# A change to a kernel

A Trainium2 kernel in Tile for eight cores. Each change is traced through the code before it is run; then its result is given, and at the end why.

## The inputs

From the reference program:

~~~python
kernel_name = 'mk_recurrent_d2_jaxref_r8_0ba7a1'
~~~

The reference program's inputs, by name, type and shape, before any split over the cores:

~~~text
L0_attn_x: bfloat16 [4, 256, 512]
L0_attn_wq: bfloat16 [512, 512]
L0_attn_wk: bfloat16 [512, 512]
L0_attn_wv: bfloat16 [512, 512]
L0_attn_wo: bfloat16 [512, 512]
L0_ffn_gate_w: bfloat16 [8, 512]
L0_ffn_gate_b: bfloat16 [8]
L0_ffn_expert_w: bfloat16 [8, 512, 512]
L0_ffn_expert_b: bfloat16 [8, 512]
L1_attn_w_qkv: bfloat16 [768, 512]
L1_attn_b_qkv: bfloat16 [768]
L1_attn_w_dense: bfloat16 [512, 512]
L1_attn_b_dense: bfloat16 [512]
L1_ffn_router_w: bfloat16 [4, 512]
L1_ffn_A: bfloat16 [4, 16, 512]
L1_ffn_B: bfloat16 [4, 512, 16]
~~~

## The kernel

This version passes the check below.

~~~python
import numpy as np
import ml_dtypes
import concourse.bass as bass
from concourse import mybir
from concourse.libnrt import (
    PhysicalAddress,
    get_dma_mask_from_physical,
    logical_to_physical_core_id,
)
F32 = mybir.dt.float32
BF = mybir.dt.bfloat16
H = mybir.dt.float16
U32 = mybir.dt.uint32
ALU = mybir.AluOpType
ACTF = mybir.ActivationFunctionType
AX = mybir.AxisListType
NEG = -1.0e30
EPS = 1e-5
def input_shard_spec():
    return {
        "L0_attn_x": (("core_a", "core_b"), None, None),
        "L0_attn_wq": ("hbm", None),
        "L0_attn_wk": ("hbm", None),
        "L0_attn_wv": ("hbm", None),
        "L1_attn_w_qkv": ("hbm", None),
        "L1_attn_b_qkv": ("hbm",),
    }
def _tables():
    p = np.arange(128)
    th = np.arange(256).astype(np.float32)
    inv = (1.0 / np.float32(1e6) ** (np.arange(0, 16, 2, dtype=np.float32) / np.float32(16))).astype(np.float32)
    fr = (th[:, None] * inv[None, :]).astype(np.float32)
    emb = np.concatenate([fr, fr], -1)
    c1, s1 = np.cos(emb), np.sin(emb)
    s1 = np.concatenate([-s1[:, :8], s1[:, 8:]], -1)
    c0, s0 = np.cos(th), np.sin(th)
    tab = np.zeros((128, 80), np.float32)
    for b in range(2):
        r = p + 128 * b
        tab[:, 3 * b], tab[:, 3 * b + 1], tab[:, 3 * b + 2] = c0[r], s0[r], -s0[r]
        tab[:, 16 + 16 * b : 32 + 16 * b] = c1[r]
        tab[:, 48 + 16 * b : 64 + 16 * b] = s1[r]
    cst = np.zeros((128, 520 + 1024), np.float32)
    cst[:, 0:128] = np.eye(128)
    cst[:, 256:384] = np.where(p[None, :] > p[:, None], NEG, 0)
    cst[:, 384:512] = np.where(p[:, None] > p[None, :], NEG, 0)
    cst[:, 512:520] = np.arange(8)[None, :]
    for i in range(4):
        src = 32 * ((p // 32 + i) % 4) + p % 32
        cst[:, 520 + 128 * i : 648 + 128 * i] = cst[src, 256:384]
        cst[:, 1032 + 128 * i : 1160 + 128 * i] = cst[src, 384:512]
    return tab, cst.astype(ml_dtypes.bfloat16)
def _pair_target(arm):
    me = arm.logical
    rank = me % 8
    dst = me - rank + (rank ^ 1)
    ps, pd = _phys(arm, me), _phys(arm, dst)
    return PhysicalAddress.from_phys(pd), get_dma_mask_from_physical(ps, pd)
def _phys(arm, logical):
    return logical_to_physical_core_id(logical, arm.node_id_4, trn_type="TRN2")
def _to_zero(arm, rank):
    me = arm.logical - arm.logical % 8 + rank
    ps, pd = _phys(arm, me), _phys(arm, arm.logical - arm.logical % 8)
    return PhysicalAddress.from_phys(pd), get_dma_mask_from_physical(ps, pd)
def kernel(tc, ins, outs):
    nc = tc.nc
    v, s, g, te, sy = nc.vector, nc.scalar, nc.gpsimd, nc.tensor, nc.sync
    tab_np, cst_np = _tables()
    tab_d = nc.inline_tensor(tab_np, name="tab_d")
    cst_d = nc.inline_tensor(cst_np, name="cst_d")
    idh_d = nc.inline_tensor(np.eye(128, dtype=np.float16), name="idh_d")
    x = ins["L0_attn_x"]
    out = outs[0]
    groups = [list(range(8))]
    ENG = mybir.EngineType
    with (
        tc.sbuf_pool(name="one", bufs=1) as one,
        tc.sbuf_pool(name="wk", bufs=2) as wk,
        tc.psum_pool(name="psA", bufs=7) as psA,
        tc.psum_pool(name="psB", bufs=1) as psB,
    ):
        xt = [one.tile([128, 512], BF, name=f"x{b}") for b in range(2)]
        sy.dma_start(out=xt[0][:], in_=x[0, 0:128, :])
        s.dma_start(out=xt[1][:], in_=x[0, 128:256, :])
        half = s.partition_id() % 2
        xo_ = one.tile([128, 512], BF, name="xown")
        s.dma_start(out=xo_[:], in_=x[0, bass.ds(half * 128, 128), :])
        cst = one.tile([128, 1544], BF, name="cst")
        idh = one.tile([128, 128], H, name="idh")
        sy.dma_start(out=idh[:], in_=idh_d[:, :])
        warm = one.tile([128, 1], F32, name="warm")
        g.memset(warm[:], 0.0)
        s.activation(warm[:], warm[:], ACTF.Tanh)
        tab = one.tile([128, 80], F32, name="tab")
        s.dma_start(out=tab[:], in_=tab_d[:, :])
        s.dma_start(out=cst[:], in_=cst_d[:, :])
        def wT(name, src, rows):
            t = one.tile([128, 4, rows], BF, name=name)
            sy.dma_start_transpose(out=t[:], in_=src)
            return t
        def wN(name, src):
            n = src.shape[0] // 128
            t = one.tile([128, n, 512], BF, name=name)
            sy.dma_start(out=t[:], in_=src.rearrange("(o p) c -> p o c", p=128))
            return t
        gw = one.tile([12, 512], BF, name="gw")
        gb = one.tile([128, 8], BF, name="gb")
        eb = one.tile([8, 512], BF, name="eb")
        bq = one.tile([1, 384], BF, name="bq")
        bd = one.tile([1, 512], BF, name="bd")
        bn = one.tile([128, 4, 4, 16], BF, name="bn")
        s.dma_start(out=gw[0:8, :], in_=ins["L0_ffn_gate_w"][:, :])
        s.dma_start(out=gw[8:12, :], in_=ins["L1_ffn_router_w"][:, :])
        s.dma_start(out=gb[:], in_=ins["L0_ffn_gate_b"][:].unsqueeze(0).to_broadcast([128, 8]))
        wkT = wT("wkT", ins["L0_attn_wk"][:, :], 256)
        wqT = wT("wqT", ins["L0_attn_wq"][:, :], 256)
        wvT = wT("wvT", ins["L0_attn_wv"][:, :], 256)
        ewT = []
        for e in range(8):
            ewT.append(wT(f"ewT{e}", ins["L0_ffn_expert_w"][e, :, :], 512))
            if e == 0:
                sy.dma_start(out=eb[:], in_=ins["L0_ffn_expert_b"][:, :])
        woT = wT("woT", ins["L0_attn_wo"][:, :], 512)
        wqkvT = wT("wqkvT", ins["L1_attn_w_qkv"][:, :], 384)
        aT = wT("aT", ins["L1_ffn_A"][:, :, :].flatten_outer_dims(), 64)
        sy.dma_start(out=bq[:], in_=ins["L1_attn_b_qkv"][:].unsqueeze(0))
        wdn = wN("wdn", ins["L1_attn_w_dense"][:, :])
        sy.dma_start(out=bd[:], in_=ins["L1_attn_b_dense"][:].unsqueeze(0))
        for e in range(4):
            sy.dma_start(out=bn[:, :, e, :], in_=ins["L1_ffn_B"][e, :, :].rearrange("(o p) r -> p o r", p=128))
        idb = cst[:, 0:128]
        triS2, triS, triT = cst[:, 128:384], cst[:, 256:384], cst[:, 384:512]
        ms = tc.manual_schedule(engines={ENG.PE, ENG.DVE, ENG.Activation, ENG.Pool})
        ms.__enter__()
        onesb = one.tile([128, 128], BF, name="onesb")
        g.memset(onesb[:], 1.0)
        kpads, qpads = [], []
        for i, val in enumerate((-4.0, -16.0)):
            kp = one.tile([128, 2, 16, 32], H, name=f"kp{i}")
            qp = one.tile([128, 2, 16, 32], H, name=f"qp{i}")
            kpads.append(kp)
            qpads.append(qp)
        ev = [one.tile([128, 7, 256], BF, name=f"ev{i}") for i in range(2)]
        def pads(i):
            g.memset(kpads[i][:], 0.0)
            g.memset(kpads[i][:, :, :, 16:17], (-4.0, -16.0)[i])
            g.memset(qpads[i][:], 0.0)
        pads(0)
        mhalf = one.tile([128, 1], F32, name="mhalf")
        v.memset(mhalf[:], -0.5)
        def rstd(mv, name):
            rs = one.tile([128, 1], F32, name="rs" + name)
            ve = wk.tile([128, 1], F32, name="ve")
            v.tensor_scalar(ve[:], mv[:, 1:2], EPS, None, op0=ALU.add)
            g.tensor_tensor(rs[:], ve[:], mhalf[:], op=ALU.pow)
            return rs
        def layernorm(src, name):
            st = wk.tile([128, 6], F32, name="st")
            mv = one.tile([128, 2], F32, name="mv" + name)
            v.bn_stats(st[:], src)
            v.bn_aggr(mv[:], st[:])
            return mv, rstd(mv, name)
        def normed(src, mv, rs, name):
            xn = one.tile([128, 512], H, name="xn" + name)
            v.tensor_scalar(xn[:], src, mv[:, 0:1], rs[:], op0=ALU.subtract, op1=ALU.mult)
            return xn
        def transpose4(dst, src, copy):
            ps = psA.tile([128, 4, 128], H, name="psa")
            for c in range(4):
                te.transpose(ps[:, c, :], src[:, c * 128 : (c + 1) * 128], idh[:])
            copy(dst, ps[:])
        def vcopy(d, a):
            v.tensor_copy(d, a)
        def scopy(d, a):
            s.activation(d, a, ACTF.Copy)
        xnT = one.tile([128, 4, 2, 128], H, name="xnT")
        mv_a, rs_a = layernorm(xt[0][:], "00")
        st1 = wk.tile([128, 6], F32, name="st")
        v.bn_stats(st1[:], xt[1][:])
        xn_a = normed(xt[0][:], mv_a, rs_a, "00")
        mv_b = one.tile([128, 2], F32, name="mv01")
        v.bn_aggr(mv_b[:], st1[:])
        rs_b = rstd(mv_b, "01")
        transpose4(xnT[:, :, 0, :], xn_a[:], vcopy)
        xn_b = normed(xt[1][:], mv_b, rs_b, "01")
        transpose4(xnT[:, :, 1, :], xn_b[:], vcopy)
        va0 = one.tile([128, 2, 16, 17], H, name="va0")
        g.memset(va0[:, :, :, 16:17], 1.0)
        va1 = one.tile([128, 2, 4, 17], H, name="va1")
        g.memset(va1[:, :, :, 16:17], 1.0)
        iota8 = one.tile([128, 8], F32, name="iota8")
        g.tensor_copy(iota8[:], cst[:, 512:520])
        for t in ev:
            g.memset(t[:], 0.0)
        def proj(w, b):
            ps = psA.tile([128, 256], F32, name="psa")
            for c in range(4):
                te.matmul(ps[:], lhsT=xnT[:, c, b, :], rhs=w[:, c, :], start=c == 0, stop=c == 3)
            return ps
        def rope0(ps, b, pad, between):
            pv = ps[:].rearrange("p (h n t) -> p h n t", n=8, t=2)
            a = wk.tile([128, 16, 8, 2], F32, name="ra")
            s.activation(a[:], pv, ACTF.Copy, scale=tab[:, 3 * b : 3 * b + 1])
            o = pad[:, b, :, 0:16].rearrange("p h (n t) -> p h n t", t=2)
            v.scalar_tensor_tensor(o[:, :, :, 0], pv[:, :, :, 1], tab[:, 3 * b + 2 : 3 * b + 3], a[:, :, :, 0], op0=ALU.mult, op1=ALU.add)
            between()
            v.scalar_tensor_tensor(o[:, :, :, 1], pv[:, :, :, 0], tab[:, 3 * b + 1 : 3 * b + 2], a[:, :, :, 1], op0=ALU.mult, op1=ALU.add)
            between()
        def turn(dst, pad, b, scale, copy):
            ps = psA.tile([128, 4, 128], H, name="psa")
            for c in range(4):
                te.transpose(ps[:, c, :], pad[:, b, 4 * c : 4 * c + 4, :].rearrange("p h r -> p (h r)"), idh[:])
            if copy is s:
                s.activation(dst[:, :, b, :], ps[:], ACTF.Copy, scale=scale)
            else:
                v.tensor_scalar(dst[:, :, b, :], ps[:], scale, None, op0=ALU.mult)
        gT = one.tile([128, 4, 12], BF, name="gT")
        xTo = one.tile([128, 4, 128], BF, name="xTo")
        def top(lg):
            m8 = wk.tile([128, 8], F32, name="m8")
            i8 = wk.tile([128, 8], U32, name="i8")
            f8 = wk.tile([128, 8], F32, name="f8")
            v.max(m8[:], lg)
            yield
            v.max_index(i8[:], m8[:], lg)
            yield
            v.tensor_copy(f8[:], i8[:])
            yield
            tops.append((m8, f8))
        tops = []
        oh = one.tile([128, 8], BF, name="oh")
        psls = []
        def gate_steps():
            st = wk.tile([128, 6], F32, name="st")
            mv0 = one.tile([128, 2], F32, name="mvown")
            v.bn_stats(st[:], xo_[:])
            yield
            v.bn_aggr(mv0[:], st[:])
            yield
            rs0 = rstd(mv0, "own")
            yield
            psl = psls[0]
            t8 = wk.tile([128, 8], F32, name="t8")
            v.tensor_scalar(t8[:], psl[:, 1, :], mv0[:, 0:1], None, op0=ALU.mult)
            yield
            lg = wk.tile([128, 8], F32, name="lg")
            v.tensor_tensor(lg[:], psl[:, 0, :], t8[:], op=ALU.subtract)
            yield
            v.scalar_tensor_tensor(lg[:], lg[:], rs0[:], gb[:], op0=ALU.mult, op1=ALU.add)
            yield
            yield from top(lg[:])
            v.tensor_scalar(oh[:], iota8[:], tops[0][1][:, 0:1], None, op0=ALU.is_equal)
            yield
        gate = gate_steps()
        def gstep():
            next(gate, 0)
        def nop():
            pass
        kT0 = one.tile([128, 4, 2, 128], H, name="kT0")
        qT0 = one.tile([128, 4, 2, 128], H, name="qT0")
        pk0 = proj(wkT, 0)
        rope0(pk0, 0, kpads[0], nop)
        pq0 = proj(wqT, 0)
        rope0(pq0, 0, qpads[0], nop)
        psg = psB.tile([128, 4, 12], BF, name="psb")
        for c in range(4):
            te.transpose(psg[:, c, :], gw[:, c * 128 : (c + 1) * 128], cst[0:12, 0:12])
        scopy(gT[:], psg[:])
        turn(kT0, kpads[0], 0, 1.0, s)
        pk1 = proj(wkT, 1)
        psx = psB.tile([128, 4, 128], BF, name="psb")
        for c in range(4):
            te.transpose(psx[:, c, :], xo_[:, c * 128 : (c + 1) * 128], idb)
        turn(qT0, qpads[0], 0, 0.25, v)
        rope0(pk1, 1, kpads[0], nop)
        scopy(xTo[:], psx[:])
        pq1 = proj(wqT, 1)
        for _ in range(3):
            gstep()
        psl = psB.tile([128, 2, 8], F32, name="psb")
        psls.append(psl)
        for c in range(4):
            te.matmul(psl[:, 1, :], lhsT=onesb[:], rhs=gT[:, c, 0:8], start=c == 0, stop=c == 3)
        for c in range(4):
            te.matmul(psl[:, 0, :], lhsT=xTo[:, c, :], rhs=gT[:, c, 0:8], start=c == 0, stop=c == 3, skip_group_check=True)
        rope0(pq1, 1, qpads[0], gstep)
        def vproj():
            ps = psB.tile([128, 2, 256], F32, name="psb")
            for b in range(2):
                for c in range(4):
                    te.matmul(ps[:, b, :], lhsT=xnT[:, c, b, :], rhs=wvT[:, c, :], start=c == 0, stop=c == 3, skip_group_check=True)
            scopy(va0[:, :, :, 0:16], ps[:].rearrange("p b (h d) -> p b h d", d=16))
        rows = [slice(32 * i, 32 * i + 32) for i in range(4)]
        class attention:
            def __init__(self, name, kT, qT, qpad, scale, va_of):
                self.kT, self.qT, self.qpad, self.scale, self.va = kT, qT, qpad, scale, va_of
                self.ctx = one.tile([128, 2, 256], H, name="ctx" + name)
                self.ctxT = one.tile([128, 2, 2, 128], H, name="ctxT" + name)
                self.qTm = one.tile([128, 4, 2, 128], H, name="qTm" + name)
                self.p0, self.p1 = [None] * 4, {}
            def quad(self, n=4):
                return [psA.tile([128, 2, 2, 128], F32, name="psa") for _ in range(n)]
            def mask(self, ps, tri, part):
                off = 520 if tri is triS else 1032
                for i in range(4):
                    for r in range(4):
                        c = (r + i) % 4
                        d = ps[i][rows[c], :, :, :].rearrange("p a b k -> p (a b) k") if part is None else ps[i][rows[c], :, part, :]
                        t = cst[rows[r], off + 128 * i : off + 128 * i + 128].unsqueeze(1).to_broadcast([32, d.shape[1], 128])
                        te.matmul(d, lhsT=idb[rows[r], 32 * r : 32 * r + 32], rhs=t, start=True, stop=False, skip_group_check=True, tile_position=(32 * r, 32 * c))
            def pre(self):
                self.ps0 = self.quad()
                self.mask(self.ps0, triS, None)
            def s_b0(self, f, mid):
                ps = self.ps0
                for c in range(4):
                    for gg in range(4):
                        te.matmul(ps[gg][:, c // 2, c % 2, :], lhsT=self.qT[rows[gg], c, 0, :], rhs=self.kT[rows[gg], c, 0, :], start=False, stop=True, skip_group_check=True)
                mid()
                qp = self.qpad[:, 0, :, 16].rearrange("p (c g) -> p c g", g=4)
                for gg in range(4):
                    v.tensor_reduce(qp[:, :, gg], ps[gg][:].rearrange("p a b k -> p (a b) k"), axis=AX.X, op=ALU.max)
                    f(0)
            def s_b1(self, x):
                ps = self.quad()
                self.mask(ps, triS, 1)
                for cc in range(2):
                    for gg in range(4):
                        te.matmul(ps[gg][:, cc, :, :], lhsT=self.qT[rows[gg], 2 * x + cc, 1, :], rhs=self.kT[rows[gg], 2 * x + cc, :, :], start=False, stop=True, skip_group_check=True)
                qp = self.qpad[:, 1, 8 * x : 8 * x + 8, 16].rearrange("p (c g) -> p c g", g=4)
                for gg in range(4):
                    v.tensor_reduce(qp[:, :, gg], ps[gg][:].rearrange("p c b k -> p c (b k)"), axis=AX.X, op=ALU.max)
            def m_t(self, b, c0, c1):
                pm = psB.tile([128, c1 - c0, 128], H, name="psb")
                for c in range(c0, c1):
                    te.transpose(pm[:, c - c0, :], self.qpad[:, b, 4 * c : 4 * c + 4, :].rearrange("p h r -> p (h r)"), idh[:])
                s.activation(self.qTm[:, c0:c1, b, :], pm[:], ACTF.Copy, scale=self.scale)
            def t_b0(self):
                ps = self.quad()
                self.mask(ps, triT, None)
                for c in range(4):
                    for gg in range(4):
                        te.matmul(ps[gg][:, c // 2, c % 2, :], lhsT=self.kT[rows[gg], c, 0, :], rhs=self.qTm[rows[gg], c, 0, :], start=False, stop=True, skip_group_check=True)
                for gg in range(4):
                    pt = wk.tile([128, 4, 128], H, name=f"p0{gg}")
                    s.activation(pt[:], ps[gg][:].rearrange("p a b k -> p (a b) k"), ACTF.Exp)
                    self.p0[gg] = pt
            def t_b1(self, x):
                ps = self.quad()
                self.mask(ps, triT, 1)
                for cc in range(2):
                    for kb in range(2):
                        for gg in range(4):
                            te.matmul(ps[gg][:, cc, kb, :], lhsT=self.kT[rows[gg], 2 * x + cc, kb, :], rhs=self.qTm[rows[gg], 2 * x + cc, 1, :], start=False, stop=True, skip_group_check=True)
                for gg in range(4):
                    pt = wk.tile([128, 2, 2, 128], H, name=f"p1{gg}")
                    s.activation(pt[:], ps[gg][:], ACTF.Exp)
                    self.p1[x, gg] = pt
            def norm(self, po, b, h0, n):
                rec = wk.tile([128, 16], F32, name="rec")
                v.reciprocal(rec[:, 0:n], po[:, 0:n, 16])
                v.tensor_tensor(self.ctx[:, b, 16 * h0 : 16 * (h0 + n)].rearrange("p (h d) -> p h d", d=16), po[:, 0:n, 0:16], rec[:, 0:n].unsqueeze(2).to_broadcast([128, n, 16]), op=ALU.mult)
            def pv_b0(self):
                po = psA.tile([128, 16, 17], F32, name="psa")
                for gg in range(4):
                    for c in range(4):
                        te.matmul(po[:, 4 * c + gg, :], lhsT=self.p0[gg][:, c, :], rhs=self.va(0, 4 * c + gg), start=True, stop=True, skip_group_check=True)
                self.norm(po, 0, 0, 16)
            def pv_b1(self, x):
                po = psA.tile([128, 8, 17], F32, name="psa")
                for gg in range(4):
                    for cc in range(2):
                        hl = 4 * cc + gg
                        for kb in range(2):
                            te.matmul(po[:, hl, :], lhsT=self.p1[x, gg][:, cc, kb, :], rhs=self.va(kb, 8 * x + hl), start=kb == 0, stop=kb == 1, skip_group_check=True)
                self.norm(po, 1, 8 * x, 8)
            def ctx_t(self, b):
                pc = psB.tile([128, 2, 128], H, name="psb")
                for x in range(2):
                    te.transpose(pc[:, x, :], self.ctx[:, b, x * 128 : (x + 1) * 128], idh[:])
                scopy(self.ctxT[:, b, :, :], pc[:])
            def run(self, f, mid, scale):
                self.s_b0(f, mid)
                self.s_b1(0)
                f(1)
                self.m_t(0, 0, 4)
                self.t_b0()
                f(2)
                self.s_b1(1)
                f(3)
                self.m_t(1, 0, 2)
                self.t_b1(0)
                self.pv_b0()
                f(4)
                self.m_t(1, 2, 4)
                self.t_b1(1)
                f(5)
                self.pv_b1(0)
                self.ctx_t(0)
                f(6)
                self.pv_b1(1)
                f(7)
                self.ctx_t(1)
                return self.ctxT
        ohT = one.tile([8, 128], BF, name="ohT")
        ohB = one.tile([128, 8, 128], H, name="ohB")
        xe = one.tile([128, 8, 4, 128], H, name="xe")
        psy = psA.tile([128, 512], F32, name="psa")
        hg = g.partition_id() % 2
        def moe_steps():
            pso = psB.tile([8, 128], BF, name="psb")
            te.transpose(pso[:], oh[:], idb)
            scopy(ohT[:], pso[:])
            for i in range(2):
                psd = psB.tile([128, 4, 128], F32, name="psb")
                for e in range(4):
                    te.matmul(psd[:, e, :], lhsT=oh[:, 4 * i + e : 4 * i + e + 1].to_broadcast([128, 128]), rhs=idb, start=True, stop=True, skip_group_check=True)
                scopy(ohB[:, 4 * i : 4 * i + 4, :], psd[:])
                for e in range(4 * i, 4 * i + 4):
                    g.tensor_tensor(xe[:, e, :, :].unsqueeze(2), xnT[:, :, bass.ds(hg, 1), :], ohB[:, e, :].unsqueeze(1).unsqueeze(1).to_broadcast([128, 4, 1, 128]), op=ALU.mult)
                yield
            te.matmul(psy[:], lhsT=ohT[:], rhs=eb[:], start=True, stop=False)
            for e in range(8):
                for c in range(4):
                    te.matmul(psy[:], lhsT=xe[:, e, c, :], rhs=ewT[e][:, c, :], start=False, stop=(e == 7 and c == 3))
                    yield
        def flipw(dst, src, n, cc):
            ps = psA.tile([128, n, 128], BF, name="psa")
            for ob in range(n):
                te.transpose(ps[:, ob, :], src[:, ob, cc * 128 : (cc + 1) * 128], idb)
            scopy(dst[:, cc, :], ps[:].rearrange("p n o -> p (n o)"))
        wdT = one.tile([128, 4, 512], BF, name="wdT")
        bT = one.tile([64, 512], BF, name="bT")
        moe = moe_steps()
        def fill(n):
            for _ in range(n):
                if next(moe, 0) == 0:
                    break
        def fill0(i):
            fill((0, 2, 3, 5, 6, 6, 4, 3)[i])
        def mid0():
            turn(kT0, kpads[0], 1, 1.0, s)
            turn(qT0, qpads[0], 1, 0.25, s)
            for _ in range(8):
                gstep()
            fill(2)
            vproj()
        att0 = attention("0", kT0, qT0, qpads[0], 0.25, lambda b, h: va0[:, b, h, :])
        att0.pre()
        cT0 = att0.run(fill0, mid0, 0.25)
        def silu_u(ps, name):
            th = wk.tile([128, 512], F32, name="th")
            s.activation(th[:], ps, ACTF.Tanh, scale=0.5)
            u = wk.tile([128, 512], F32, name="u")
            v.scalar_tensor_tensor(u[:], th[:], 1.0, ps, op0=ALU.add, op1=ALU.mult)
            return u
        cF = [one.tile([128, 4, 128], H, name=f"cF{i}") for i in range(2)]
        xF = one.tile([128, 2, 4, 128], H, name="xF")
        g.tensor_copy(ev[0][0:1, 0, 0:1], woT[0:1, 0, 0:1])
        g.tensor_copy(ev[0][0:1, 0, 1:2], wqkvT[0:1, 0, 0:1])
        g.tensor_copy(ev[0][0:1, 0, 2:3], aT[0:1, 0, 0:1])
        cc_cm = tc.collective(replica_groups=groups, shared_outs=[cF[0][:], cF[1][:], xF[:], ev[0][:], ev[1][:]], sems=5)
        coll = cc_cm.__enter__()
        pads(1)
        def swap(k, dst_of, src_of, own_src_of):
            sem = coll.sems[k]
            for arm in tc.SwitchCoreId([ENG.Pool], n=512):
                pa, mask = _pair_target(arm)
                h = (arm.logical % 8) & 1
                coll.remote_dma(dst_of(h), src_of(1 - h), remote_sem=sem, pid=pa.pnc, routing_id=pa.rid, dma_engine_mask=mask)
                g.tensor_copy(dst_of(h), own_src_of(h))
                coll.wait_inc(sem, bin(mask).count("1"), acquire=[dst_of(1 - h)])
        swap(0, lambda h: cF[0][:, 2 * h : 2 * h + 2, :], lambda b: cT0[:, b, :, :], lambda b: cT0[:, b, :, :])
        fill(40)
        u0 = silu_u(psy[:], "0")
        pss = [psA.tile([128, 256], F32, name="psa") for _ in range(2)]
        for hh in range(2):
            for c in range(4):
                te.matmul(pss[hh][:], lhsT=cF[0][:, c, :], rhs=woT[:, c, 256 * hh : 256 * hh + 256], start=c == 0, stop=c == 3)
        def gate_w(u, ps, hh):
            w = wk.tile([128, 256], F32, name="w")
            v.scalar_tensor_tensor(w[:], u[:, 256 * hh : 256 * hh + 256], 0.5, ps, op0=ALU.mult, op1=ALU.mult)
            return w
        x1 = one.tile([128, 512], F32, name="x1")
        st2 = wk.tile([128, 2, 6], F32, name="st2")
        w = [None, None]
        w[0] = gate_w(u0, pss[0][:], 0)
        w[1] = gate_w(u0, pss[1][:], 1)
        for hh in range(2):
            cs = slice(256 * hh, 256 * hh + 256)
            v.tensor_tensor(x1[:, cs], w[hh][:], xo_[:, cs], op=ALU.add)
        for hh in range(2):
            v.bn_stats(st2[:, hh, :], x1[:, 256 * hh : 256 * hh + 256])
        mv1 = one.tile([128, 2], F32, name="mv1")
        v.bn_aggr(mv1[:], st2[:])
        rs1 = rstd(mv1, "1")
        xn1 = normed(x1[:], mv1, rs1, "1")
        psb_ = psA.tile([64, 512], BF, name="psa")
        for ob in range(4):
            te.transpose(psb_[:, ob * 128 : (ob + 1) * 128], bn[:, ob, :, :].rearrange("p e r -> p (e r)"), idb)
        scopy(bT[:], psb_[:])
        for cc in range(4):
            flipw(wdT, wdn, 4, cc)
        pq = []
        for b in range(2):
            ps = psA.tile([128, 4, 6, 16], F32, name="psa")
            te.matmul(ps[:].rearrange("p k m d -> p (k m d)"), lhsT=onesb[0:1, :], rhs=bq[:], start=True, stop=False)
            pq.append(ps)
        xn1T = one.tile([128, 4, 128], H, name="xn1T")
        transpose4(xn1T[:], xn1[:], vcopy)
        swap(1, lambda h: xF[:, h, :, :], lambda b: xn1T[:], lambda b: xn1T[:])
        psr = psB.tile([128, 2, 64], F32, name="psb")
        for c in range(4):
            te.matmul(psr[:, 0, :], lhsT=xn1T[:, c, :], rhs=aT[:, c, :], start=c == 0, stop=c == 3)
        for c in range(4):
            te.matmul(psr[:, 1, 0:4], lhsT=xn1T[:, c, :], rhs=gT[:, c, 8:12], start=c == 0, stop=c == 3)
        lg4 = one.tile([128, 8], F32, name="lg4")
        g.memset(lg4[:], -3.0e38)
        v.tensor_copy(lg4[:, 0:4], psr[:, 1, 0:4])
        for _ in top(lg4[:]):
            pass
        m8, f8 = tops[1]
        df = wk.tile([128, 4], F32, name="df")
        v.tensor_tensor(df[:, 0:1], m8[:, 1:2], m8[:, 0:1], op=ALU.subtract)
        s.activation(df[:, 1:2], df[:, 0:1], ACTF.Exp)
        v.tensor_scalar(df[:, 2:3], df[:, 1:2], 1.0, None, op0=ALU.add)
        v.reciprocal(df[:, 3:4], df[:, 2:3])
        g4 = wk.tile([128, 2, 4], F32, name="g4")
        v.tensor_scalar(df[:, 2:3], df[:, 3:4], 4.0, None, op0=ALU.mult)
        v.tensor_scalar(g4[:, 0, :], iota8[:, 0:4], f8[:, 1:2], df[:, 1:2], op0=ALU.is_equal, op1=ALU.mult)
        v.scalar_tensor_tensor(g4[:, 1, :], iota8[:, 0:4], f8[:, 0:1], g4[:, 0, :], op0=ALU.is_equal, op1=ALU.add)
        v.tensor_scalar(g4[:, 0, :], g4[:, 1, :], df[:, 2:3], None, op0=ALU.mult)
        mid = wk.tile([128, 4, 16], BF, name="mid")
        v.tensor_tensor(mid[:], psr[:, 0, :].rearrange("p (e r) -> p e r", e=4), g4[:, 0, :].unsqueeze(2).to_broadcast([128, 4, 16]), op=ALU.mult)
        midT = wk.tile([64, 128], BF, name="midT")
        def lora_steps():
            psm = psB.tile([64, 128], BF, name="psb")
            te.transpose(psm[:], mid[:].rearrange("p e r -> p (e r)"), idb)
            scopy(midT[:], psm[:])
            yield
            te.matmul(psd1[:], lhsT=midT[:], rhs=bT[:], start=True, stop=True)
            yield
        psd1 = psA.tile([128, 512], F32, name="psa")
        kT1 = one.tile([128, 4, 2, 128], H, name="kT1")
        qT1 = one.tile([128, 4, 2, 128], H, name="qT1")
        att1 = attention("1", kT1, qT1, qpads[1], 1.0 / 16, lambda b, h: va1[:, b, h // 4, :])
        att1.pre()
        for b in range(2):
            pf = pq[b][:].rearrange("p k m d -> p (k m d)")
            for c in range(4):
                te.matmul(pf, lhsT=xF[:, b, c, :], rhs=wqkvT[:, c, :], start=False, stop=c == 3)
        def rope1(b):
            ps = pq[b]
            c16, s16 = tab[:, 16 + 16 * b : 32 + 16 * b], tab[:, 48 + 16 * b : 64 + 16 * b]
            def bc(a, n):
                return a.unsqueeze(1).unsqueeze(1).to_broadcast([128, 4, 5, n])
            t1 = wk.tile([128, 4, 5, 16], H, name="r1")
            t2 = wk.tile([128, 4, 5, 16], H, name="r2")
            v.tensor_tensor(t1[:], ps[:, :, 0:5, :], bc(c16, 16), op=ALU.mult)
            v.tensor_tensor(t2[:, :, :, 0:8], ps[:, :, 0:5, 8:16], bc(s16[:, 0:8], 8), op=ALU.mult)
            v.tensor_tensor(t2[:, :, :, 8:16], ps[:, :, 0:5, 0:8], bc(s16[:, 8:16], 8), op=ALU.mult)
            g.tensor_tensor(
                kpads[1][:, b, :, :].rearrange("p (k i) d -> p k i d", k=4)[:, :, :, 0:16],
                t1[:, :, 4:5, :].to_broadcast([128, 4, 4, 16]), t2[:, :, 4:5, :].to_broadcast([128, 4, 4, 16]), op=ALU.add)
            v.tensor_tensor(qpads[1][:, b, :, :].rearrange("p (k i) d -> p k i d", k=4)[:, :, :, 0:16], t1[:, :, 0:4, :], t2[:, :, 0:4, :], op=ALU.add)
            s.activation(va1[:, b, :, 0:16], ps[:, :, 5, :], ACTF.Copy)
        rope1(0)
        turn(qT1, qpads[1], 0, 1.0 / 16, v)
        turn(kT1, kpads[1], 0, 1.0, s)
        rope1(1)
        def mid1():
            turn(qT1, qpads[1], 1, 1.0 / 16, s)
            turn(kT1, kpads[1], 1, 1.0, s)
        lora = lora_steps()
        def fill1(i):
            if 0 < i < 3:
                next(lora, 0)
        cT1 = att1.run(fill1, mid1, 1.0 / 16)
        swap(2, lambda h: cF[1][:, 2 * h : 2 * h + 2, :], lambda b: cT1[:, b, :, :], lambda b: cT1[:, b, :, :])
        u1 = silu_u(psd1[:], "1")
        pss1 = [psA.tile([128, 256], F32, name="psa") for _ in range(2)]
        for hh in range(2):
            te.matmul(pss1[hh][:], lhsT=onesb[0:1, :], rhs=bd[:, 256 * hh : 256 * hh + 256], start=True, stop=False)
        for hh in range(2):
            for c in range(4):
                te.matmul(pss1[hh][:], lhsT=cF[1][:, c, :], rhs=wdT[:, c, 256 * hh : 256 * hh + 256], start=False, stop=c == 3)
        for hh in range(2):
            cs = slice(256 * hh, 256 * hh + 256)
            xo = one.tile([128, 256], BF, name=f"xo{hh}")
            wh = gate_w(u1, pss1[hh][:], hh)
            v.tensor_tensor(xo[:], wh[:], x1[:, cs], op=ALU.add)
            for arm in tc.SwitchCoreId([ENG.Pool], n=512):
                rank = arm.logical % 8
                if rank == 0:
                    total = sum(bin(_to_zero(arm, r)[1]).count("1") for r in range(1, 8))
                    coll.wait_inc(coll.sems[3 + hh], total, acquire=[ev[hh][:]])
                else:
                    pa, mask = _to_zero(arm, rank)
                    coll.remote_dma(ev[hh][:, rank - 1, :], xo[:], remote_sem=coll.sems[3 + hh], pid=pa.pnc, routing_id=pa.rid, dma_engine_mask=mask)
            flat = out[:, :, :].rearrange("b (h p) f -> p (b h) f", p=128)
            sy.dma_start(out=flat[:, 0, cs], in_=xo[:])
            (sy, s)[hh].dma_start(out=flat[:, 1:8, cs], in_=ev[hh][:])
        ms.__exit__(None, None, None)
        cc_cm.__exit__(None, None, None)
~~~

## The check

Each version is built for the chip and then run in the instruction-level simulator with its race detector on. The run must end, and the outputs must be finite and agree with the reference within bounds. A version can fail by a data race, a semaphore race, a deadlock, NaN or inf, wrong values, a read of memory that it has not written, or a refusal by the build. The simulator fills memory that was never written with NaN and refuses most reads of bytes that still belong to an earlier tile. Tile gives a tile its slot at its first write; tiles of one tag take their slots in the order in which the code first writes them, while other ready work may be reordered; a deadlock over slots is found when the kernel is built.

## Change 1, to the kernel above

~~~diff
--- before.py
+++ after.py
@@ -228,7 +228,8 @@
             yield
             tops.append((m8, f8))
         tops = []
-        oh = one.tile([128, 8], BF, name="oh")
+        oh = one.tile([128, 8], F32, name="oh")
+        ohb = one.tile([128, 8], BF, name="ohb")
         psls = []
         def gate_steps():
             st = wk.tile([128, 6], F32, name="st")
@@ -250,6 +251,7 @@
             yield
             yield from top(lg[:])
             v.tensor_scalar(oh[:], iota8[:], tops[0][1][:, 0:1], None, op0=ALU.is_equal)
+            g.tensor_copy(ohb[:], oh[:])
             yield
         gate = gate_steps()
         def gstep():
@@ -402,28 +404,28 @@
                 f(7)
                 self.ctx_t(1)
                 return self.ctxT
+        xnTo = one.tile([128, 4, 1, 128], H, name="xnTo")
+        hg = g.partition_id() % 2
+        g.tensor_copy(xnTo[:], xnT[:, :, bass.ds(hg, 1), :])
         ohT = one.tile([8, 128], BF, name="ohT")
-        ohB = one.tile([128, 8, 128], H, name="ohB")
-        xe = one.tile([128, 8, 4, 128], H, name="xe")
-        psy = psA.tile([128, 512], F32, name="psa")
-        hg = g.partition_id() % 2
+        yacc = one.tile([128, 512], F32, name="yacc")
         def moe_steps():
+            for e in range(8):
+                ps = psA.tile([128, 512], F32, name="psa")
+                for c in range(4):
+                    te.matmul(ps[:], lhsT=xnTo[:, c, 0, :], rhs=ewT[e][:, c, :], start=c == 0, stop=c == 3)
+                    if c == 3:
+                        ye = wk.tile([128, 512], F32, name="ye")
+                        s.activation(ye[:], ps[:], ACTF.Copy, scale=oh[:, e : e + 1])
+                        (v if e == 7 else g).tensor_tensor(yacc[:], yacc[:], ye[:], op=ALU.add)
+                    yield
+        def moe_bias():
             pso = psB.tile([8, 128], BF, name="psb")
-            te.transpose(pso[:], oh[:], idb)
+            te.transpose(pso[:], ohb[:], idb)
             scopy(ohT[:], pso[:])
-            for i in range(2):
-                psd = psB.tile([128, 4, 128], F32, name="psb")
-                for e in range(4):
-                    te.matmul(psd[:, e, :], lhsT=oh[:, 4 * i + e : 4 * i + e + 1].to_broadcast([128, 128]), rhs=idb, start=True, stop=True, skip_group_check=True)
-                scopy(ohB[:, 4 * i : 4 * i + 4, :], psd[:])
-                for e in range(4 * i, 4 * i + 4):
-                    g.tensor_tensor(xe[:, e, :, :].unsqueeze(2), xnT[:, :, bass.ds(hg, 1), :], ohB[:, e, :].unsqueeze(1).unsqueeze(1).to_broadcast([128, 4, 1, 128]), op=ALU.mult)
-                yield
-            te.matmul(psy[:], lhsT=ohT[:], rhs=eb[:], start=True, stop=False)
-            for e in range(8):
-                for c in range(4):
-                    te.matmul(psy[:], lhsT=xe[:, e, c, :], rhs=ewT[e][:, c, :], start=False, stop=(e == 7 and c == 3))
-                    yield
+            ps = psA.tile([128, 512], F32, name="psa")
+            te.matmul(ps[:], lhsT=ohT[:], rhs=eb[:], start=True, stop=True)
+            scopy(yacc[:], ps[:])
         def flipw(dst, src, n, cc):
             ps = psA.tile([128, n, 128], BF, name="psa")
             for ob in range(n):
@@ -437,14 +439,17 @@
                 if next(moe, 0) == 0:
                     break
         def fill0(i):
-            fill((0, 2, 3, 5, 6, 6, 4, 3)[i])
+            if i == 1:
+                vproj()
+                moe_bias()
+            fill((0, 4, 4, 4, 4, 4, 2, 2)[i])
         def mid0():
             turn(kT0, kpads[0], 1, 1.0, s)
-            turn(qT0, qpads[0], 1, 0.25, s)
             for _ in range(8):
                 gstep()
-            fill(2)
-            vproj()
+            fill(4)
+            turn(qT0, qpads[0], 1, 0.25, s)
+            fill(4)
         att0 = attention("0", kT0, qT0, qpads[0], 0.25, lambda b, h: va0[:, b, h, :])
         att0.pre()
         cT0 = att0.run(fill0, mid0, 0.25)
@@ -472,7 +477,7 @@
                 coll.wait_inc(sem, bin(mask).count("1"), acquire=[dst_of(1 - h)])
         swap(0, lambda h: cF[0][:, 2 * h : 2 * h + 2, :], lambda b: cT0[:, b, :, :], lambda b: cT0[:, b, :, :])
         fill(40)
-        u0 = silu_u(psy[:], "0")
+        u0 = silu_u(yacc[:], "0")
         pss = [psA.tile([128, 256], F32, name="psa") for _ in range(2)]
         for hh in range(2):
             for c in range(4):
~~~

### Trace

1. Hunks in order.
 - `oh` turns from BF to F32, and a BF tile `ohb` is added.
 - The last gate step gains `g.tensor_copy(ohb[:], oh[:])` on Pool.
 - `ohB`, `xe` and the long-lived `psy` (tag psa) go. `xnTo` [128,4,1,128] H, filled by a Pool copy at a runtime offset, and `yacc` [128,512] F32 come in.
 - `moe_steps` now takes one psa tile per expert, scales it into `ye` (wk, 2 slots) and adds into `yacc`. A separate `moe_bias` does the bias matmul and writes `yacc`.
 - `fill0` gains `vproj()` and `moe_bias()` at i == 1, and its counts change.
 - `mid0` now has `fill(4)`, the `qT0` turn, then `fill(4)`.
 - `silu_u` reads `yacc[:]`.

2. `oh` and `ohb`. The gate has ten yields: bn_stats, bn_aggr, rstd, t8, lg, the second lg, max, max_index, f8, oh. Three are run by `for _ in range(3)`, two by `rope0(pq1, 1, qpads[0], gstep)`, and up to eight by `mid0`, so 13 calls cover ten. `oh` is therefore written in code before the first `fill(4)` of `mid0`, which closes the question whether `scale=oh[:, e : e + 1]` has a writer. `oh` is now F32 as a [128,1] scale operand of an ACTIVATE, which the Trainium skill's ScalarE page describes as a per-partition pointer operand. `ohb` is written by Pool in that same step, from SBUF to SBUF, and is read by the transpose in `moe_bias` later; BF into a BF psum tile with `idb` BF. Legal.

3. `xnTo`. `g.tensor_copy(xnTo[:], xnT[:, :, bass.ds(hg, 1), :])` stands after both `transpose4(xnT...)` calls and before `moe_steps` is started. `hg` is set on the line above. Shapes: [128,4,1,128] on both sides. SBUF only, so Pool may do it. The matmul operand `xnTo[:, c, 0, :]` is [128,128], against `ewT[e][:, c, :]` [128,512], giving [128,512] fp32 = 2048 bytes, one bank. The H against BF pairing has the types that `xe` and `ewT` had. Sound.

4. Space. Per partition `ohB` frees 8*128*2 = 2048 bytes and `xe` frees 8*4*128*2 = 8192. Added are `xnTo` 1024, `yacc` 2048, `ye` 2*2048 = 4096, and small tiles. The total falls by about 3 KiB.

5. Psum slots of tag psa, 7 of them. `att0.pre()` fills four. In `mid0` the order on TensorE is: s_b0 matmuls, turn kT0 (fifth), e=0 (sixth), turn qT0 (seventh), e=1 (needs a free slot). Does the eighth tile wait on something that waits on it? The turn kT0 tile is released by an ACT copy, the first ACT work in `mid0`, which depends only on the transposes and so frees it. ACT's `ye` for e=0 waits on `oh`, whose VectorE chain was issued before the reduces of s_b0. The four quads are then released by `v.tensor_reduce`, so s_b1 gets its four. No cycle appears.
 At f(1), `vproj` takes the single psb slot, released by its `scopy`; `pso` follows, released by the next `scopy`. The psa bias tile is released by another `scopy`.

6. `ye`, two slots. e=0 and e=1 fill them, and e=2 needs e=0's Pool add to be finished. Pool's add waits only on ACT's `ye` and the earlier `yacc` value. For e=7 the add moves to VectorE, `(v if e == 7 else g)`, which depends on Pool's e=6 add through `yacc`; Tile tracks that dependency. No suspicion is left over the ordering of these adds.

7. The generator by hand. Each `next` runs one matmul; the fourth of each expert also emits the ACT scale and the add, then yields. `yield` gives None, and `next(moe, 0) == 0` is false, so `fill(4)` runs exactly one expert.
 - `mid0`: first `fill(4)` runs e=0, second runs e=1.
 - f(0), called four times: `fill(0)`, nothing.
 - f(1): `vproj`, `moe_bias`, then `fill(4)` runs e=2.
 - f(2) to f(5): e=3, 4, 5, 6.
 - f(6) and f(7): two steps each, finishing e=7. 8 + 20 + 4 = 32 steps. `fill(40)` then just ends the generator.

8. Who writes `yacc` first? `run` calls `self.s_b0(f, mid)`, and `mid()` is called inside it, before any `f`. So the first instruction to touch `yacc` is, for e=0, `g.tensor_tensor(yacc[:], yacc[:], ye[:], op=ALU.add)`. It reads all 2048 bytes of `yacc` in each partition.
 Is there an earlier writer? `yacc = one.tile([128, 512], F32, name="yacc")` writes nothing. No memset of `yacc` is printed. The only non-accumulating write is `scopy(yacc[:], ps[:])` in `moe_bias`, reached only from `if i == 1` in `fill0`, after `self.s_b0` and `self.s_b1(0)`. Nothing closes this suspicion: the e=0 add reads bytes that no instruction wrote under that name.

9. Could a reordering place the bias copy first? Both touch `yacc`, and Tile tracks dependencies in the order the code writes them. The e=0 add comes first, the e=1 add second, and the bias copy must wait for both as a write after read and write. The order is fixed, whatever the timing.

10. What follows if the read is let through. Never-written memory is NaN, so `yacc` after e=0 is NaN, and after e=1 as well. Then `scopy(yacc[:], ps[:])` overwrites every column with the bias, which is finite, and e=2 to e=7 are added. Tokens routed to expert 0 or 1 would end with the bias alone, so the output would also be wrong for them. The NaN itself would not reach an output, but the uninitialised read would have occurred long before.

11. Remaining places. `u0 = silu_u(yacc[:], "0")` reads SBUF, with one fp32 tensor `th` and one `yacc`, after e=7; legal. Moving `vproj` to f(1) still places the write of `va0[:, :, :, 0:16]` ahead of `pv_b0` (after f(3)). The moved qT0 turn still stands before `s_b1(0)`, its first reader for block 1. Both close.

12. Weighing. The read of `yacc` by the e=0 add is certain on every schedule and comes first in execution. The loss of experts 0 and 1 is certain too but only later, at the output. No build cycle or space problem was found. The forecast is a failure at a read of memory never written, with NaN on the way as the nearest alternative form and wrong values behind that.

Verdict before the run: it reads memory that it has not written, or goes out of bounds (chance of passing: 2 in 100).

### Result

The version read memory that it had not written, or went out of bounds.

~~~text
concourse.bass_interp.WorkerFailure: Worker process crashed during simulation: 1 (exit code 1), 2 (exit code 1), 3 (exit code 1), 4 (exit code 1), 5 (exit code 1), 6 (exit code 1), 7 (exit code 1), 8 (exit code 1)
Worker 1 raised RuntimeError: Attempt to read data for sbuf tensor yacc_317 (id: 74) accessed memory that's uninitialized
(The other workers' errors are in this exception's `raised`, and on stderr.)
~~~

## Trying a fix

Step 8 of the trace found it. The message's `yacc_317` is the 512-column F32 tile `yacc`; Pool's e=0 add, emitted by the first `fill(4)` of `mid0`, reads it, while `scopy(yacc[:], ps[:])` comes only at f(1). The bias copy has to come first.

~~~diff
--- before.py
+++ after.py
@@ -442,5 +442,4 @@
             if i == 1:
                 vproj()
-                moe_bias()
             fill((0, 4, 4, 4, 4, 4, 2, 2)[i])
         def mid0():
@@ -448,4 +447,5 @@
             for _ in range(8):
                 gstep()
+            moe_bias()
             fill(4)
             turn(qT0, qpads[0], 1, 0.25, s)
~~~

The bias copy now writes all 512 columns of `yacc` before the e=0 add, and nothing overwrites experts 0 and 1. `ohb` is written by the last gate step. The bias tile is the sixth of tag psa and e=0 the seventh; the qT0 turn takes a slot freed by an ACT copy that needs no later TensorE work. `pso` waits for the gate's reads of `psl`, already issued. A hidden second fault is the main remaining risk. Chance of passing: 88 in 100.

The patched version passed the check.

The run confirms that, with the bias copy first, the message is gone and outputs agree; the version was not run on a chip. It cures the fault: experts 0 and 1 now add onto the bias instead of being erased. In TensorE's order the matmuls of e=0 now stand behind the transpose of `ohb`, which waits for the gate.

## Why change 1 failed

The rule that decides is that an add may not read an SBUF tile before something has written that tile; it comes from the check. An accumulating add counts as a read of its destination. In the kernel before change 1 the bias matmul with `start=True` opened `psy` ahead of all experts, in one generator, so the first access wrote without reading.

The late copy breaks a second rule: a plain write into an accumulator must precede every term. One move meets both. A memset of `yacc` alone would have quieted the read and left that loss. A chip would be harmed too, by the code: tokens routed to experts 0 and 1 would keep the bias alone (not run).

The trace in hindsight. Step 8 decided it: it looked for an earlier writer and found only the later copy. Step 7 supplied the order, and its counts hold: 8 steps in `mid0`, 20 over `f(1)` to `f(5)`, 4 in the last two, 32 in all. Step 4's fall of about 3 KiB also recounts: 10240 bytes freed against 7168 added for `xnTo`, `yacc` and `ye`.

The second fault, in step 10, is the bias copy overwriting experts 0 and 1; no run showed it alone, and the patched version does not have it, since its copy comes first. The pass also shows no slot deadlock over psa, psb or `ye` in that version, where `mid0` takes one more psa tile and one more psb tile than before the patch.

To carry over. When a PSUM accumulation becomes separate adds into an SBUF tile, find the first instruction in issue order that touches the tile and check that it writes without reading. Then check that no later plain copy erases earlier terms.
